# A change to a kernel

A Trainium2 kernel in raw Bass. Each change is traced through the code before it is run; then its result is given, and at the end why.

## The inputs

From the reference program:

~~~python
kernel_name = 'mk_flamingo_gated_d1_seqx_r8_33a254'
~~~

The reference program's inputs, by name, type and shape:

~~~text
x: float32 [16, 128, 256]
ctx_2048: float32 [16, 128, 256]
g_xattn: float32 [1]
g_ffn: float32 [1]
L0_xattn_ssm_kernel: float32 [16, 256]
L0_xattn_D: float32 [16]
L0_ffn_Wg: float32 [256, 8]
L0_ffn_W1: float32 [8, 256, 352]
L0_ffn_W3: float32 [8, 256, 352]
L0_ffn_W2: float32 [8, 352, 256]
L0_ffn_sw1: float32 [256, 352]
L0_ffn_sw3: float32 [256, 352]
L0_ffn_sw2: float32 [352, 256]
~~~

## The kernel

This version passes the check below. Parts that the changes do not touch are left out, as marked.

~~~python
from contextlib import ExitStack
import concourse.bass as bass
from concourse import mybir
F32 = mybir.dt.float32
F32R = mybir.dt.float32r
I32 = mybir.dt.int32
ALU = mybir.AluOpType
ACT = mybir.ActivationFunctionType
AX_X = mybir.AxisListType.X
P = 128
B, CH, L = 16, 128, 256
DH = 8
H = CH // DH
BLK = L // P
NG = 4
GB = B // NG
PL = BLK * GB
NPL = 36
KVH = NPL * PL
QPL = 12
CW = QPL * PL
E, HID, CAP = 8, 352, B * CH // 8
KPAD = L + P - 1
HC = (0, 128, HID - 128)
AGAIN = 2 * 128 - HC[2]
GUW, DW = 2 * 2 * HID, 3 * L
ROW = L + 2
EPS = 1e-5
UNITS = H // 2
CONV = NG * UNITS
XRING, BRING = 3, 3
F0_SLOT = 17
OUT_OF_RANGE = 4096.0
SHARED_USES = 31
SLOTS = F0_SLOT + SHARED_USES
SPLIT_SLOTS = {0: 12, 1: 18}
WIDE_USES = CONV + 2 - F0_SLOT
SGS = 3
LAG = 2
PRODS = 3
POOL_UNITS = (1, 3, 5)
def by_pool(s):
    return s % UNITS in POOL_UNITS
def pool_slots(s):
    return sum(by_pool(k) for k in range(s + 1))
def wait_products(eng, s, by_dve, by_gpsimd):
    if by_pool(s):
        eng.wait_ge(by_gpsimd, pool_slots(s))
    else:
        eng.wait_ge(by_dve, s + 1 - pool_slots(s))
STEPS = {
# ... lines 52 to 55 left out
PREPARING = ("ln1_stats", "ln1_scale", "ln1_apply", "turn_q")
def due(step, s):
    g, late = divmod(s - STEPS[step], UNITS)
    g += 1 if step in PREPARING else -1
    low = 1 if step in PREPARING else 0
    return g if late == 0 and low <= g < NG else -1
def kv_due(s):
    g, u = divmod(s, UNITS)
    return (g + 1, u // 2) if u % 2 == 0 and g + 1 < NG else (-1, 0)
def transposing_uses():
    uses = [("q", 0, 0), ("q", 0, 1)]
    for s in range(SLOTS):
        for what, step, parts in (("r", "residual", 2), ("q", "turn_q", 2), ("xT", "turn_xT", 2),
                                  ("logits", "logits", 1), ("pos", "places", 1)):
            if due(step, s) >= 0:
                uses += [(what, due(step, s), k) for k in range(parts)]
    uses += [("xe", e, 0) for e in range(E)]
    return uses
TP = transposing_uses()
TP_AT = {use: n for n, use in enumerate(TP)}
BY_ACT = {"q": True, "xT": False, "xe": False, "r": False, "logits": False, "pos": False}
def feed_forward_uses():
    uses = []
    for n in range(16):
        uses += [("gu", n, 0), ("gu", n, 1)]
        if n > 0:
            uses += [("y", n - 1, 0)]
        uses += [("gu", n, 2)]
    return uses + [("y", 15, 0)]
FU = feed_forward_uses()
FU_AT = {use: n for n, use in enumerate(FU)}
GU_SEQ = [use for use in FU if use[0] == "gu"]
GU_NUM = {use: n for n, use in enumerate(GU_SEQ)}
def rounding_due(n):
    if n == len(FU) - 1:
        return len(GU_SEQ) - 1
    return GU_NUM[FU[n]] - 1 if FU[n][0] == "gu" else -1
def weight_set(blk):
    return max(0, blk - 7)
def build(nc, x, ctxt, kpad, skip_d, g_x, g_f, wg, w1, w3, w2, sw1, sw3, sw2, out):
    xd = nc.dram_tensor("xd_scratch", (E * CAP, ROW), F32, kind="Internal").ap()
    base = nc.dram_tensor("base_scratch", (B * CH, L), F32, kind="Internal").ap()
    out_rows = out.rearrange("b c l -> (b c) l")
    with ExitStack() as ctx:
        def sb(name, shape, dt=F32):
            return ctx.enter_context(nc.sbuf_tensor(name, shape, dt))
        def sem(name):
            return ctx.enter_context(nc.semaphore(name))
# ... lines 104 to 106 left out
        kv = sb("kv", [P, 2, H * KVH])
# ... lines 108 to 116 left out
        wgh = sb("wgh", [P, 2, E], F32R)
        wgl = sb("wgl", [P, 2, E], F32R)
        w_gu = sb("w_gu", [P, GUW])
        w_d = sb("w_d", [P, DW])
        wh_gu = sb("wh_gu", [P, 2, GUW], F32R)
        wl_gu = sb("wl_gu", [P, 2, GUW], F32R)
        wh_d = sb("wh_d", [P, 2, DW], F32R)
        wl_d = sb("wl_d", [P, 2, DW], F32R)
        sg = sb("sg", [P, SGS, 256])
        hTh = sb("hTh", [P, 2, 3, 256], F32R)
        hTl = sb("hTl", [P, 2, 3, 256], F32R)
        stats = sb("stats", [P, GB, 6])
        mv = sb("mv", [P, GB, 2])
        veps = sb("veps", [P, GB])
# ... lines 131 to 158 left out
        after, o = kv[:, 0, :], 0
        xe = after[:, o:o + XRING * 2 * ROW].rearrange("p (i t n) -> p i t n", i=XRING, t=2)
        o += XRING * 2 * ROW
        bg = after[:, o:o + BRING * 2 * L].rearrange("p (i t n) -> p i t n", i=BRING, t=2)
        o += BRING * 2 * L
        fin = after[:, o:o + 4 * L].rearrange("p (i t n) -> p i t n", i=2, t=2)
        w_gu2, w_d2 = kv[:, 1, 0:GUW], kv[:, 1, GUW:GUW + DW]
        tok = sb("tok", [P, E, 2], I32)
        tv = sb("tv", [P, 2])
        z = [ctx.enter_context(nc.psum_tensor(f"z{i}", [P, 2, 512], F32)) for i in range(2)]
        fb = [ctx.enter_context(nc.psum_tensor(f"fb{i}", [P, 512], F32)) for i in range(2)]
        tp = [ctx.enter_context(nc.psum_tensor(f"tp{i}", [P, 512], F32)) for i in range(2)]
# ... lines 171 to 173 left out
        toep_in = [sem(f"toep_in{k}") for k in range(4)]
        small_in = sem("small_in")
        weights_in = [sem(f"weights_in{w}") for w in range(2)]
        wg_high = sem("wg_high")
        wg_low = sem("wg_low")
        w_high = sem("w_high")
        w_low_dve = sem("w_low_dve")
        w_low_pool = sem("w_low_pool")
        xd_zeroed = sem("xd_zeroed")
        pool_consts = sem("pool_consts")
        dve_consts = sem("dve_consts")
# ... lines 185 to 202 left out
        f_ready = sem("f_ready")
        silu_done = sem("silu_done")
        x_high = sem("x_high")
        h_high = sem("h_high")
        h_low = sem("h_low")
        f_free = sem("f_free")
        shifted = sem("shifted")
        exp_done = sem("exp_done")
# ... lines 211 to 222 left out
        def view(t, off, dims, parts=P):
            a = t[:]
            row = a.ap[0][0]
            return bass.AP(a.tensor, a.offset + off, [[row, parts], *dims])
        def tp_wait(eng, n):
            if n >= 2:
                by_act = BY_ACT[TP[n - 2][0]]
                count = sum(BY_ACT[TP[k][0]] == by_act for k in range(n - 1))
                eng.wait_ge(tp_free_act if by_act else tp_free_dve, count)
        def f_bank(n):
            if n < WIDE_USES:
                return fb[n % 2][:, :], n - 2
            m = n - WIDE_USES + WIDE_USES % 2
            k = m % 6
            bank = fb[k][:, :] if k < 2 else z[(k - 2) // 2][:, k % 2, :]
            if m < 2:
                return bank, n - 2
            return bank, (n - 6 if m >= 6 else None)
        def plain(ap):
            return ap.bitcast(F32)
        def as_loaded(w):
            if w >= 2 and w % 2 == 0:
                return w_gu2, w_d2, weights_in[1], 64 * (w // 2)
            return w_gu[:, :], w_d[:, :], weights_in[0], 64 * ((w + 1) // 2 + 1)
        def turned(n):
            return sum(use[0] in ("xT", "xe") for use in TP[:n + 1])
        def wait_high(eng, w, part):
            eng.wait_ge(w_high, 2 * w + part + 1)
        def weights_split(eng, w):
            eng.wait_ge(w_low_dve, 2 * w + 2)
            eng.wait_ge(w_low_pool, w + 1)
        norms = [("ln1", 0)]
        for s in range(SLOTS):
            norms += [(what, due(what + "_stats", s)) for what in ("ln1", "ln2") if due(what + "_stats", s) >= 0]
        NORM_AT = {what: n for n, what in enumerate(norms)}
        def norm_read(eng, n):
            what, g = norms[n]
            eng.wait_ge(xn_done if what == "ln1" else xrow_done, g + 1)
        def load_rows(sp, e):
            if e == 0:
                for i in range(2):
                    sp.wait_ge(scattered[i], 16 * B // 2)
            if e >= XRING:
                sp.wait_ge(tp_ready, TP_AT[("xe", e - XRING, 0)] + 1)
                sp.wait_ge(tok_done, e - XRING + 1)
                sp.wait_ge(f_free, FU_AT[("y", 8 + e - XRING, 0)] + 1)
            sp.dma_start(xe[:, e % XRING, :, :],
                         xd[e * CAP:(e + 1) * CAP, :].rearrange("(t p) n -> p t n", p=P)).then_inc(xe_in[e % XRING], 16)
        def kv_planes(g, c, o, a, dims_kv, dims_ct):
            return (view(kv, (g % 2) * H * KVH + 4 * c * KVH + o, [[KVH, 4], *dims_kv]),
                    view(ct, (g % 2) * H * CW + 4 * c * CW + a, [[CW, 4], *dims_ct]))
        def kv_products(eng, g, c, first, done):
            n = 4 - first
            dst, left = kv_planes(g, c, 64 * first, 0, [[64, n], [1, 64]], [[0, n], [1, 64]])
            _, right = kv_planes(g, c, 0, PL * first, [], [[PL, n], [1, 64]])
            eng.tensor_tensor(dst, left, right, ALU.mult)
            dst, left = kv_planes(g, c, 256, 0, [[1, 32]], [[1, 32]])
            _, right = kv_planes(g, c, 0, 32, [], [[1, 32]])
            eng.tensor_tensor(dst, left, right, ALU.mult).then_inc(done, 1)
        def kv_place_free(eng, g):
            eng.wait_ge(ctx_in[g], 16)
            if g >= 2:
                eng.wait_ge(z_ready, UNITS * (g - 1))
# ... lines 286 to 289 left out
            def mul(o, zo, qo, od, zd, qd):
                return eng.tensor_tensor(view(prod, p0 + o, [[512, 2], *od]), view(src, zc + zo, [[stride, 2], *zd]),
                                         view(qr, q0 + qo, [[CW, 2], *qd]), ALU.mult)
# ... lines 293 to 299 left out
        def _(sp):
            def load_ctx(g):
                if g >= 2:
                    sp.wait_ge(kv_pool, 4 * (g - 2) + 3)
                    sp.wait_ge(kv_square, 4 * (g - 2) + 3)
                    if g == 2:
                        sp.wait_ge(kv_dve, 1)
                sp.dma_start(ct[:, g % 2, :], ctxt[g]).then_inc(ctx_in[g], 16)
            def load_x(g):
                sp.dma_start(x_sb[:, GB * g:GB * (g + 1), :],
                             x[GB * g:GB * (g + 1)].rearrange("b c l -> c b l")).then_inc(x_in[g], 16)
            def load_toeplitz(k):
                src = bass.AP(kpad.tensor, kpad.offset + 4 * k * KPAD, [[1, P], [KPAD, 4], [1, L]])
                sp.dma_start(toep[:, 4 * k:4 * k + 4, :], src).then_inc(toep_in[k], 16)
            def load_weights(w):
                if w == 2:
                    sp.wait_ge(z_ready, CONV)
                elif w >= 1:
                    weights_split(sp, max(0, w - 2))
                a1, a3, a2 = (sw1, sw3, sw2) if w == 0 else (w1[w - 1], w3[w - 1], w2[w - 1])
                gu, down, done, _ = as_loaded(w)
                for m, a in ((0, a1), (1, a3)):
                    sp.dma_start(gu[:, m * 2 * HID:(m + 1) * 2 * HID].rearrange("p (k n) -> p k n", k=2),
                                 a.rearrange("(k p) n -> p k n", p=P)).then_inc(done, 16)
                sp.dma_start(down[:, 0:2 * L].rearrange("p (k n) -> p k n", k=2),
                             a2[0:256, :].rearrange("(k p) n -> p k n", p=P)).then_inc(done, 16)
                sp.dma_start(down[AGAIN:P, 2 * L:3 * L], a2[256:HID, :]).then_inc(done, 16)
            sp.dma_start(ct[:, 0, 0:4 * CW], ctxt[0, :, 0:4 * CW]).then_inc(ctx_first, 16)
            load_toeplitz(0)
            load_x(0)
# ... lines 330 to 336 left out
            load_ctx(1)
            load_x(1)
            load_weights(0)
            load_x(2)
            load_x(3)
            load_ctx(2)
            sp.wait_ge(dve_consts, 5)
            xd_flat = xd.rearrange("(p q r) n -> q p (r n)", p=P, q=4)
            for k in range(4):
                sp.dma_start(xd_flat[k], zeros).then_inc(xd_zeroed, 16)
            load_ctx(3)
            load_weights(1)
            load_weights(3)
            for n in range(8):
                sp.wait_ge(f_free, FU_AT[("y", n, 0)] + 1)
                for dst in (out, base.rearrange("(b c) l -> b c l", c=CH)):
                    sp.dma_start(dst[2 * n:2 * n + 2].rearrange("b c l -> c b l"),
# ... lines 354 to 356 left out
                if n == 6:
                    for e in range(2):
                        load_rows(sp, e)
            for e in range(2, E):
                load_rows(sp, e)
                if e + 2 <= E:
                    load_weights(e + 2)
            for i in range(2):
                sp.wait_ge(stored[i], 16 * 2 * (E // 2))
        @block.gpsimd
        def _(pool):
            linked = [0]
            def chain(ins):
                linked[0] += 1
                ins.then_inc(plink, 1)
                pool.wait_ge(plink, linked[0])
            def scale_and_bias(n):
                pool.wait_ge(stats_done, n + 1)
                if n >= 1:
                    norm_read(pool, n - 1)
                chain(pool.tensor_tensor(rstd[:, :], veps[:, :], mhalf[:, :], ALU.pow))
                pool.tensor_tensor(nbias[:, :], mneg[:, :], rstd[:, :], ALU.mult).then_inc(rstd_done, 1)
# ... lines 379 to 382 left out
            pool.affine_select(out=anti[:, :], in_=anti[:, :], compare_op=ALU.not_equal, fill=1.0, base=1 - P,
                               pattern=[[1, P]], channel_multiplier=1).then_inc(pool_consts, 1)
            pool.wait_ge(dve_consts, 5)
            kv_place_free(pool, 0)
            kv_products(pool, 0, 1, 1, kv_pool)
# ... lines 388 to 390 left out
            pool.affine_select(out=tri[:, :], in_=ones[:, :], compare_op=ALU.is_ge, fill=0.0, base=-1,
                               pattern=[[1, P]], channel_multiplier=-1).then_inc(pool_consts, 1)
            pool.iota(ebase[:, :, :], pattern=[[0, GB], [CAP, E]], base=0, channel_multiplier=0,
                      allow_small_or_imprecise_dtypes=True).then_inc(pool_consts, 1)
            pool.iota(prio[:, :, :], pattern=[[0, GB], [-1, E]], base=E, channel_multiplier=0,
                      allow_small_or_imprecise_dtypes=True).then_inc(pool_consts, 1)
            def split_up(w):
                wait_high(pool, w, 0)
                up = slice(2 * HID, 4 * HID)
                pool.tensor_tensor(wl_gu[:, w % 2, up], as_loaded(w)[0][:, up], plain(wh_gu[:, w % 2, up]),
                                   ALU.subtract).then_inc(w_low_pool, 1)
            for s in range(SLOTS):
                for what in ("ln1", "ln2"):
# ... lines 404 to 416 left out
                if s == CONV:
                    pool.wait_ge(z_ready, CONV)
                    pool.memset(bg[:, :, :, :], 0.0).then_inc(pool_consts, 1)
                    pool.memset(w_d2[0:AGAIN, 2 * L:3 * L], 0.0).then_inc(pool_consts, 1)
                g = due("scatter", s)
                if g >= 0:
                    if g == 0:
# ... lines 424 to 439 left out
            def gather(e):
                pool.wait_ge(tok_done, e + 1)
                if e == 0:
                    pool.wait_ge(base_stored, 16 * 16)
                    pool.wait_ge(pool_consts, 7)
                if e >= BRING:
                    pool.wait_ge(f_free, FU_AT[("y", 8 + e - BRING, 0)] + 1)
                for t in range(2):
                    pool.indirect_dma_start(
                        out=bg[:, e % BRING, t, :], out_offset=None, in_=base,
                        in_offset=bass.IndirectOffsetOnAxis(ap=tok[:, e, t:t + 1], axis=0),
                        bounds_check=B * CH - 1, oob_is_err=False).then_inc(gathered[e % BRING], 16)
# ... lines 452 to 465 left out
        def _(act):
            def normalise(n, dst, free):
                what, g = norms[n]
                act.wait_ge(rstd_done, n + 1)
                free()
                for b in range(GB):
                    last = act.activation(dst(b), x_sb[:, GB * g + b, :], ACT.Identity,
                                          bias=nbias[:, b:b + 1], scale=rstd[:, b:b + 1])
                last.then_inc(xn_done if what == "ln1" else xrow_done, 1)
            def norm1(g):
                def free():
                    if g >= 1:
                        act.wait_ge(tp_ready, TP_AT[("q", g - 1, 1)] + 1)
                normalise(NORM_AT[("ln1", g)], lambda b: xn[:, b, :], free)
            def norm2(g):
                def free():
                    if g == 1:
                        act.wait_ge(xd_zeroed, 16 * 4)
                    if g >= 2:
                        act.wait_ge(scattered[g % 2], 16 * GB)
                normalise(NORM_AT[("ln2", g)], lambda b: xrow[:, g % 2, b, 0:L], free)
            def squares(g, c):
                kv_place_free(act, g)
                dst, src = kv_planes(g, c, 0, 0, [[1, 64]], [[1, 64]])
                act.activation(dst, src, ACT.Square).then_inc(kv_square, 1)
            def z_copy(s):
                k = pool_slots(s)
                act.wait_ge(z_ready, s + 1)
                if k > 2:
                    act.wait_ge(prods_pool, k - 2)
                act.activation(view(zs, ((k - 1) % 2) * 2 * KVH, [[KVH, 2], [1, KVH]]),
                               z[s % 2][:, :, 0:KVH], ACT.Copy).then_inc(zs_done, 1)
# ... lines 498 to 511 left out
            def xT_high(g):
                if g >= 2:
                    act.wait_ge(f_ready, FU_AT[("gu", 2 * (g - 2) + 1, 2)] + 1)
                for k in range(2):
                    n = TP_AT[("xT", g, k)]
                    act.wait_ge(tp_ready, n + 1)
                    act.activation(xTh[:, g % 2, k, :], tp[n % 2][:, :], ACT.Copy).then_inc(x_high, 1)
            def exponentials(g):
                act.wait_ge(shifted, g + 1)
                if g >= 1:
                    act.wait_ge(gate_done, g)
                act.activation(ex[:, :, :], sh[:, :, :], ACT.Exp).then_inc(exp_done, 1)
            def silu(n):
                kind, blk, c = FU[n]
                if kind != "gu":
                    return
                k = GU_NUM[FU[n]]
                act.wait_ge(f_ready, n + 1)
                if k >= SGS:
                    act.wait_ge(h_low, k - SGS + 1)
                bank, _ = f_bank(n)
                act.activation(sg[:, k % SGS, :], bank[:, 0:256], ACT.Silu).then_inc(silu_done, 1)
            def hidden_high(n):
                k = rounding_due(n)
                if k < 0:
                    return
                _, blk, c = GU_SEQ[k]
                act.wait_ge(f_free, FU_AT[GU_SEQ[k]] + 1)
                if blk >= 2:
                    act.wait_ge(f_ready, FU_AT[("y", blk - 2, 0)] + 1)
                act.activation(hTh[:, blk % 2, c, :], sg[:, k % SGS, :], ACT.Copy).then_inc(h_high, 1)
            def xe_high(e):
                n = TP_AT[("xe", e, 0)]
                act.wait_ge(tp_ready, n + 1)
                act.wait_ge(f_ready, FU_AT[("gu", (5, 7)[e] if e < 2 else 8 + e - 2, 2)] + 1)
                act.activation(xTh[:, e % 2, :, 0:CAP], tp[n % 2][:, :].rearrange("p (k n) -> p k n", k=2),
                               ACT.Copy).then_inc(x_high, 1)
            def weights_high(w, part):
                i = w % 2
                gu, down, done, count = as_loaded(w)
                if part == 0:
                    act.wait_ge(done, count)
                elif w == 2:
                    act.wait_ge(pool_consts, 7)
                if w >= 2:
                    before = w + 7 - 2
                    act.wait_ge(f_ready, FU_AT[("gu", before, 2) if part == 0 else ("y", before, 0)] + 1)
                src, dst = ((gu, wh_gu), (down, wh_d))[part]
                act.activation(dst[:, i, :], src, ACT.Copy).then_inc(w_high, 1)
            act.wait_ge(small_in, 16 * 4)
            act.activation(tg[:, :], gates[:, :], ACT.Tanh).then_inc(tanh_done, 1)
            act.activation(wgh[:, :, :], wg_sb[:, :, :], ACT.Copy).then_inc(wg_high, 1)
            norm1(0)
            for c in range(1, 4):
                squares(0, c)
            q_copy(0)
            for s in range(SLOTS):
                if s < CONV and by_pool(s):
                    z_copy(s)
                if s >= F0_SLOT:
                    silu(s - F0_SLOT)
                    hidden_high(s - F0_SLOT)
                if kv_due(s)[0] >= 0:
                    squares(*kv_due(s))
                if due("ln1_apply", s) >= 0:
# ... lines 577 to 584 left out
                    exponentials(due("exp", s))
                for w in SPLIT_SLOTS:
                    if s == SPLIT_SLOTS[w]:
                        weights_high(w, 0)
                        weights_high(w, 1)
            xe_high(0)
            for n in range(SHARED_USES, len(FU)):
                kind, blk, c = FU[n]
                silu(n)
                hidden_high(n)
                if kind == "gu" and blk + 1 < 16:
                    if c == 0:
                        weights_high(weight_set(blk) + 1, 0)
                    elif c == 1:
                        xe_high(blk + 1 - 8)
                    else:
                        weights_high(weight_set(blk) + 1, 1)
        @block.vector
        def _(dve):
            linked = [0]
            def chain(ins):
                linked[0] += 1
                ins.then_inc(link, 1)
                dve.wait_ge(link, linked[0])
# ... lines 609 to 620 left out
            def products(s):
                dve.wait_ge(z_ready, s + 1)
                dve.wait_ge(q_done, s // UNITS + 1)
                if s >= PRODS:
                    dve.wait_ge(reduced, s - PRODS + 1)
                multiply(dve, s, z[s % 2], 0, 512).then_inc(prods, 1)
            def add_terms(s):
                g, u = divmod(s, UNITS)
                wait_products(dve, s, prods, prods_pool)
                if g >= 2 and u == 0:
                    dve.wait_ge(tp_ready, TP_AT[("r", g - 2, 1)] + 1)
                o = (g % 2) * H * 64 + 2 * u * 64
                dve.tensor_reduce(view(r_sb, o, [[64, 2], [1, 64]]),
                                  view(prod, (s % PRODS) * 1024, [[512, 2], [1, 64], [64, 8]]),
                                  AX_X, ALU.add).then_inc(reduced, 1)
            def first_residual(g):
                for k in range(2):
                    n = TP_AT[("r", g, k)]
                    dve.wait_ge(tp_ready, n + 1)
                    if g == 0 and k == 0:
                        dve.wait_ge(tanh_done, 1)
                    xb = x_sb[:, GB * g + 2 * k:GB * g + 2 * k + 2, :].rearrange("p b l -> p (b l)")
                    ins = dve.scalar_tensor_tensor(out=xb, in0=tp[n % 2][:, :], scalar=tg[:, 0:1], in1=xb,
                                                   op0=ALU.mult, op1=ALU.add)
                    ins.then_inc(tp_free_dve, 1)
                dve.wait_ge(tp_free_dve, sum(not BY_ACT[k[0]] for k in TP[:n + 1]))
            def bcast(t):
                return view(t, 0, [[1, GB], [0, E]])
# ... lines 649 to 671 left out
            def gate(g):
                dve.wait_ge(exp_done, g + 1)
                chain(dve.tensor_reduce(se[:, :], ex[:, :, :], AX_X, ALU.add))
                chain(dve.reciprocal(gp[:, :], se[:, :]))
                if g == 1:
                    dve.wait_ge(xd_zeroed, 16 * 4)
                if g >= 2:
                    dve.wait_ge(scattered[g % 2], 16 * GB)
                dve.tensor_scalar(xrow[:, g % 2, :, L], gp[:, :], tg[:, 1:2], None,
                                  ALU.mult).then_inc(gate_done, 1)
# ... lines 682 to 693 left out
            def feed_forward(n):
                kind, blk, c = FU[n]
                bank, _ = f_bank(n)
                if kind == "gu":
                    k = GU_NUM[FU[n]]
                    dve.wait_ge(silu_done, k + 1)
                    dve.tensor_tensor(sg[:, k % SGS, :], bank[:, 256:512], sg[:, k % SGS, :],
                                      ALU.mult).then_inc(f_free, 1)
                elif blk < 8:
                    dve.wait_ge(f_ready, n + 1)
                    xb = x_sb[:, 2 * blk:2 * blk + 2, :].rearrange("p b l -> p (b l)")
                    dve.scalar_tensor_tensor(out=xb, in0=bank, scalar=tg[:, 1:2], in1=xb,
                                             op0=ALU.mult, op1=ALU.add).then_inc(f_free, 1)
                else:
                    e = blk - 8
                    dve.wait_ge(f_ready, n + 1)
                    dve.wait_ge(gathered[e % BRING], 32 * (e // BRING + 1))
                    if e >= 2:
                        dve.wait_ge(stored[e % 2], 32 * (e // 2))
                    for t in range(2):
                        ins = dve.scalar_tensor_tensor(
                            out=fin[:, e % 2, t, :], in0=bank[:, t * L:(t + 1) * L],
                            scalar=xe[:, e % XRING, t, L:L + 1], in1=bg[:, e % BRING, t, :],
                            op0=ALU.mult, op1=ALU.add)
                    ins.then_inc(f_free, 1)
            def turned_low(what, g, k, place):
                n = TP_AT[(what, g, k)]
                dve.wait_ge(x_high, turned(n))
                if what == "xT":
                    src, high, low = tp[n % 2][:, :], xTh[:, place, k, :], xTl[:, place, k, :]
                else:
                    src = tp[n % 2][:, :].rearrange("p (k n) -> p k n", k=2)
                    high, low = xTh[:, place, :, 0:CAP], xTl[:, place, :, 0:CAP]
                dve.tensor_tensor(low, src, plain(high), ALU.subtract).then_inc(tp_free_dve, 1)
            def hidden_low(n):
                k = rounding_due(n)
                if k < 0:
                    return
                _, blk, c = GU_SEQ[k]
                dve.wait_ge(h_high, k + 1)
                if blk >= 2:
                    dve.wait_ge(f_ready, FU_AT[("y", blk - 2, 0)] + 1)
                dve.tensor_tensor(hTl[:, blk % 2, c, :], sg[:, k % SGS, :], plain(hTh[:, blk % 2, c, :]),
                                  ALU.subtract).then_inc(h_low, 1)
            def weights_low(w, part):
                wait_high(dve, w, part)
                i = w % 2
                gu, down, _, _ = as_loaded(w)
                raw, high, low, cols = ((gu, wh_gu, wl_gu, slice(0, 2 * HID)), (down, wh_d, wl_d, slice(0, DW)))[part]
                dve.tensor_tensor(low[:, i, cols], raw[:, cols], plain(high[:, i, cols]),
                                  ALU.subtract).then_inc(w_low_dve, 1)
            def tokens_of_slots(e):
                dve.wait_ge(xe_in[e % XRING], 16 * (e // XRING + 1))
                v = xe[:, e % XRING, :, L + 1]
                chain(dve.tensor_scalar(tv[:, :], v, 0.0, OUT_OF_RANGE, ALU.is_equal, ALU.mult))
                ins = dve.scalar_tensor_tensor(out=tok[:, e, :], in0=tv[:, :], scalar=-1.0, in1=v,
                                               op0=ALU.add, op1=ALU.add)
                ins.then_inc(tok_done, 1)
                dve.wait_ge(tok_done, e + 1)
            dve.memset(mhalf[:, :], -0.5).then_inc(dve_consts, 1)
            dve.memset(ones[:, :], 1.0).then_inc(dve_consts, 1)
            dve.memset(zeros, 0.0).then_inc(dve_consts, 1)
            dve.memset(acc[:, 0, :], 0.0).then_inc(dve_consts, 1)
            dve.memset(w_d[0:AGAIN, 2 * L:3 * L], 0.0).then_inc(dve_consts, 1)
            dve.wait_ge(dve_consts, 5)
            def add_skip(k):
                dve.wait_ge(toep_in[k], 16)
                for h in range(4 * k, 4 * k + 4):
                    dve.scalar_tensor_tensor(out=toep[:, h, 0:P], in0=anti[:, :], scalar=d_bc[:, h:h + 1],
                                             in1=toep[:, h, 0:P], op0=ALU.mult, op1=ALU.add).then_inc(diag_added, 1)
# ... lines 764 to 767 left out
            dve.wait_ge(small_in, 16 * 4)
            dve.wait_ge(pool_consts, 2)
            for k in range(4):
                add_skip(k)
            dve.wait_ge(wg_high, 1)
            dve.tensor_tensor(wgl[:, :, :], wg_sb[:, :, :], plain(wgh[:, :, :]), ALU.subtract).then_inc(wg_low, 1)
            for s in range(SLOTS):
                if s < CONV and not by_pool(s):
                    products(s)
                if LAG <= s < CONV + LAG:
                    add_terms(s - LAG)
                if s >= F0_SLOT:
                    feed_forward(s - F0_SLOT)
                    hidden_low(s - F0_SLOT)
                if due("residual", s) >= 0:
                    first_residual(due("residual", s))
                if due("ln1_stats", s) >= 0:
# ... lines 785 to 796 left out
                        turned_low("xT", due("turn_xT", s), k, due("turn_xT", s) % 2)
                for w in SPLIT_SLOTS:
                    if s == SPLIT_SLOTS[w]:
                        weights_low(w, 0)
                        weights_low(w, 1)
            turned_low("xe", 0, 0, 0)
            tokens_of_slots(0)
            for n in range(SHARED_USES, len(FU)):
                kind, blk, c = FU[n]
                if n == len(FU) - 1:
                    hidden_low(n)
                feed_forward(n)
                if n < len(FU) - 1:
                    hidden_low(n)
                if kind == "gu" and blk + 1 < 16:
                    if c == 0:
                        weights_low(weight_set(blk) + 1, 0)
                    elif c == 1:
                        turned_low("xe", blk + 1 - 8, 0, (blk + 1) % 2)
                        tokens_of_slots(blk + 1 - 8)
                    else:
                        weights_low(weight_set(blk) + 1, 1)
        @block.tensor
        def _(pe):
            def convolve(s):
                g, u = divmod(s, UNITS)
                c = u // 2
                if g == 0 and c == 0:
                    pe.wait_ge(kv_dve, 1)
                else:
                    pe.wait_ge(kv_pool, 4 * g + c)
                    pe.wait_ge(kv_square, 4 * g + c)
                if g == 0:
                    pe.wait_ge(diag_added, 2 * u + 2)
                if s >= 2:
                    wait_products(pe, s - 2, prods, zs_done)
                for k in range(2):
                    h = 2 * u + k
                    o = (g % 2) * H * KVH + h * KVH
                    pe.matmul(view(z[s % 2], k * 512 + GB, [[PL, NPL], [1, GB]]), toep[:, h, P:2 * P],
                              view(kv, o, [[PL, NPL], [1, GB]]), start=True, stop=False,
                              skip_group_check=True)
                    mm = pe.matmul(z[s % 2][:, k, 0:KVH], toep[:, h, 0:P], view(kv, o, [[1, KVH]]),
                                   start=False, stop=True, skip_group_check=True)
                mm.then_inc(z_ready, 1)
            def turn_q(g):
                pe.wait_ge(xn_done, g + 1)
                for k in range(BLK):
                    n = TP_AT[("q", g, k)]
                    tp_wait(pe, n)
                    for b in range(GB):
                        mm = pe.transpose(tp[n % 2][:, b * P:(b + 1) * P], xn[:, b, k * P:(k + 1) * P], ident[:, :])
                    mm.then_inc(tp_ready, 1)
            def turn_r(g):
                pe.wait_ge(reduced, UNITS * (g + 1))
                for k in range(2):
                    n = TP_AT[("r", g, k)]
                    tp_wait(pe, n)
                    for j in range(2 * BLK):
                        b, blk = 2 * k + j // BLK, j % BLK
                        src = view(r_sb, (g % 2) * H * 64 + blk * GB + b, [[PL, CH]])
                        mm = pe.transpose(tp[n % 2][:, j * P:(j + 1) * P], src, ident[:, :])
                    mm.then_inc(tp_ready, 1)
            def turn_xT(g):
                pe.wait_ge(xrow_done, g + 1)
                for k in range(2):
                    n = TP_AT[("xT", g, k)]
                    tp_wait(pe, n)
                    for b in range(GB):
                        mm = pe.transpose(tp[n % 2][:, b * P:(b + 1) * P],
                                          xrow[:, g % 2, b, k * P:(k + 1) * P], ident[:, :])
                    mm.then_inc(tp_ready, 1)
            def wait_xT(g):
                pe.wait_ge(tp_free_dve, sum(not BY_ACT[k[0]] for k in TP[:TP_AT[("xT", g, 1)] + 1]))
# ... lines 871 to 893 left out
            def feed_forward(n):
                kind, blk, c = FU[n]
                bank, before = f_bank(n)
                if before is None:
                    for s in (CONV - 2, CONV - 1):
                        wait_products(pe, s, prods, zs_done)
                elif before >= 0:
                    pe.wait_ge(f_free, before + 1)
                w = weight_set(blk)
                i = w % 2
                if kind == "gu":
                    if c == 0:
                        if blk < 8:
                            wait_xT(blk // 2)
                        else:
                            pe.wait_ge(tp_free_dve, sum(not BY_ACT[k[0]] for k in TP[:TP_AT[("xe", blk - 8, 0)] + 1]))
                        pe.wait_ge(w_low_dve, 2 * w + 1)
                        pe.wait_ge(w_low_pool, w + 1)
                    place = (blk // 2) % 2 if blk < 8 else blk % 2
                    first = (blk % 2) * 256 if blk < 8 else 0
                    for m in range(2):
                        for k in range(2):
                            col = (m * 2 + k) * HID + HC[c]
                            for j, (wt, xt) in enumerate(((wh_gu, xTh), (wl_gu, xTh), (wh_gu, xTl))):
                                mm = pe.matmul(bank[:, m * 256:(m + 1) * 256], wt[:, i, col:col + P],
                                               xt[:, place, k, first:first + 256],
                                               start=(k == 0 and j == 0), stop=(k == 1 and j == 2))
                    mm.then_inc(f_ready, 1)
                else:
                    pe.wait_ge(h_high, GU_NUM[("gu", blk, 2)] + 1)
                    pe.wait_ge(h_low, GU_NUM[("gu", blk, 2)] + 1)
                    pe.wait_ge(w_low_dve, 2 * w + 2)
                    for t in range(2):
                        for c in range(3):
                            for j, (ht, wt) in enumerate(((hTh, wh_d), (hTl, wh_d), (hTh, wl_d))):
                                mm = pe.matmul(bank[:, t * L:(t + 1) * L], ht[:, blk % 2, c, t * P:(t + 1) * P],
                                               wt[:, i, c * L:(c + 1) * L],
                                               start=(c == 0 and j == 0), stop=(c == 2 and j == 2))
                    mm.then_inc(f_ready, 1)
            def turn_xe(e):
                n = TP_AT[("xe", e, 0)]
                tp_wait(pe, n)
                pe.wait_ge(xe_in[e % XRING], 16 * (e // XRING + 1))
                for k in range(2):
                    for t in range(2):
                        mm = pe.transpose(tp[n % 2][:, k * CAP + t * P:k * CAP + (t + 1) * P],
                                          xe[:, e % XRING, t, k * P:(k + 1) * P], ident[:, :])
                mm.then_inc(tp_ready, 1)
            pe.wait_ge(pool_consts, 1)
            convolve(0)
            turn_q(0)
# ... lines 945 to 973 left out
def kernel(**inputs):
    import concourse.bacc as bacc
    from concourse.bass_utils import run_bass_kernel_spmd
    nc = bacc.Bacc("TRN2", target_bir_lowering=False, num_devices=1)
    arrays = lay_out(inputs)
    args = [nc.dram_tensor(name, v.shape, F32, kind="ExternalInput").ap() for name, v in arrays.items()]
    out = nc.dram_tensor("out", (B, CH, L), F32, kind="ExternalOutput").ap()
    build(nc, *args, out)
    r = run_bass_kernel_spmd(nc, [arrays], core_ids=[0])
    return r.results[0]["out"]
~~~

## The check

Each version is built for the chip and then run in the instruction-level simulator with its race detector on. The run must end, and the outputs must be finite and agree with the reference within bounds. A version can fail by a data race, a semaphore race, a deadlock, NaN or inf, wrong values, a read of memory that it has not written, or a refusal by the build. The simulator fills memory that was never written with NaN and refuses most reads of bytes that still belong to an earlier tile. The race detector takes semaphore waits and drains, with what follows from them, as order. Queue order serves between TensorE's matmuls and transposes, except in the row-tile case below; on another engine it does not order a compute instruction's write after an earlier compute instruction's read, whatever the distance. It also counts as data races, when nothing orders them, two engines on one PSUM bank and 32-partition quadrant, reads included; two matmuls from different row tiles of one tiling mode into one bank and quadrant; and two Pool instructions in which different Q7 cores both read or both write the same 16 partitions, the cores being counted from each operand's start partition. A wait on an engine's compute instruction covers its earlier compute instructions. Most reads of SBUF or PSUM bytes last written under another tensor's name are refused, padding included.

## Change 1, to the kernel above

~~~diff
--- before.py
+++ after.py
@@ -86,10 +86,6 @@
 FU_AT = {use: n for n, use in enumerate(FU)}
 GU_SEQ = [use for use in FU if use[0] == "gu"]
 GU_NUM = {use: n for n, use in enumerate(GU_SEQ)}
-def rounding_due(n):
-    if n == len(FU) - 1:
-        return len(GU_SEQ) - 1
-    return GU_NUM[FU[n]] - 1 if FU[n][0] == "gu" else -1
 def weight_set(blk):
     return max(0, blk - 7)
 def build(nc, x, ctxt, kpad, skip_d, g_x, g_f, wg, w1, w3, w2, sw1, sw3, sw2, out):
@@ -117,14 +113,11 @@
         wgh = sb("wgh", [P, 2, E], F32R)
         wgl = sb("wgl", [P, 2, E], F32R)
         w_gu = sb("w_gu", [P, GUW])
-        w_d = sb("w_d", [P, DW])
+        w_d = sb("w_d", [P, 2, DW])
         wh_gu = sb("wh_gu", [P, 2, GUW], F32R)
         wl_gu = sb("wl_gu", [P, 2, GUW], F32R)
-        wh_d = sb("wh_d", [P, 2, DW], F32R)
-        wl_d = sb("wl_d", [P, 2, DW], F32R)
         sg = sb("sg", [P, SGS, 256])
-        hTh = sb("hTh", [P, 2, 3, 256], F32R)
-        hTl = sb("hTl", [P, 2, 3, 256], F32R)
+        hT = sb("hT", [P, 2, 3, 256])
         stats = sb("stats", [P, GB, 6])
         mv = sb("mv", [P, GB, 2])
         veps = sb("veps", [P, GB])
@@ -162,7 +155,7 @@
         bg = after[:, o:o + BRING * 2 * L].rearrange("p (i t n) -> p i t n", i=BRING, t=2)
         o += BRING * 2 * L
         fin = after[:, o:o + 4 * L].rearrange("p (i t n) -> p i t n", i=2, t=2)
-        w_gu2, w_d2 = kv[:, 1, 0:GUW], kv[:, 1, GUW:GUW + DW]
+        w_gu2 = kv[:, 1, 0:GUW]
         tok = sb("tok", [P, E, 2], I32)
         tv = sb("tv", [P, 2])
         z = [ctx.enter_context(nc.psum_tensor(f"z{i}", [P, 2, 512], F32)) for i in range(2)]
@@ -174,6 +167,7 @@
         toep_in = [sem(f"toep_in{k}") for k in range(4)]
         small_in = sem("small_in")
         weights_in = [sem(f"weights_in{w}") for w in range(2)]
+        down_in = [sem(f"down_in{i}") for i in range(2)]
         wg_high = sem("wg_high")
         wg_low = sem("wg_low")
         w_high = sem("w_high")
@@ -203,8 +197,6 @@
         f_ready = sem("f_ready")
         silu_done = sem("silu_done")
         x_high = sem("x_high")
-        h_high = sem("h_high")
-        h_low = sem("h_low")
         f_free = sem("f_free")
         shifted = sem("shifted")
         exp_done = sem("exp_done")
@@ -242,15 +234,16 @@
             return ap.bitcast(F32)
         def as_loaded(w):
             if w >= 2 and w % 2 == 0:
-                return w_gu2, w_d2, weights_in[1], 64 * (w // 2)
-            return w_gu[:, :], w_d[:, :], weights_in[0], 64 * ((w + 1) // 2 + 1)
+                return w_gu2, weights_in[1], 32 * (w // 2)
+            return w_gu[:, :], weights_in[0], 32 * ((w + 1) // 2 + 1)
         def turned(n):
             return sum(use[0] in ("xT", "xe") for use in TP[:n + 1])
-        def wait_high(eng, w, part):
-            eng.wait_ge(w_high, 2 * w + part + 1)
         def weights_split(eng, w):
-            eng.wait_ge(w_low_dve, 2 * w + 2)
+            eng.wait_ge(w_low_dve, w + 1)
             eng.wait_ge(w_low_pool, w + 1)
+        def hidden_free(eng, blk):
+            if blk >= 2:
+                eng.wait_ge(f_ready, FU_AT[("y", blk - 2, 0)] + 1)
         norms = [("ln1", 0)]
         for s in range(SLOTS):
             norms += [(what, due(what + "_stats", s)) for what in ("ln1", "ln2") if due(what + "_stats", s) >= 0]
@@ -317,13 +310,15 @@
                 elif w >= 1:
                     weights_split(sp, max(0, w - 2))
                 a1, a3, a2 = (sw1, sw3, sw2) if w == 0 else (w1[w - 1], w3[w - 1], w2[w - 1])
-                gu, down, done, _ = as_loaded(w)
+                gu, done, _ = as_loaded(w)
                 for m, a in ((0, a1), (1, a3)):
                     sp.dma_start(gu[:, m * 2 * HID:(m + 1) * 2 * HID].rearrange("p (k n) -> p k n", k=2),
                                  a.rearrange("(k p) n -> p k n", p=P)).then_inc(done, 16)
-                sp.dma_start(down[:, 0:2 * L].rearrange("p (k n) -> p k n", k=2),
-                             a2[0:256, :].rearrange("(k p) n -> p k n", p=P)).then_inc(done, 16)
-                sp.dma_start(down[AGAIN:P, 2 * L:3 * L], a2[256:HID, :]).then_inc(done, 16)
+                if w >= 2:
+                    sp.wait_ge(f_ready, FU_AT[("y", w + 7 - 2, 0)] + 1)
+                sp.dma_start(w_d[:, w % 2, 0:2 * L].rearrange("p (k n) -> p k n", k=2),
+                             a2[0:256, :].rearrange("(k p) n -> p k n", p=P)).then_inc(down_in[w % 2], 16)
+                sp.dma_start(w_d[AGAIN:P, w % 2, 2 * L:3 * L], a2[256:HID, :]).then_inc(down_in[w % 2], 16)
             sp.dma_start(ct[:, 0, 0:4 * CW], ctxt[0, :, 0:4 * CW]).then_inc(ctx_first, 16)
             load_toeplitz(0)
             load_x(0)
@@ -395,7 +390,7 @@
             pool.iota(prio[:, :, :], pattern=[[0, GB], [-1, E]], base=E, channel_multiplier=0,
                       allow_small_or_imprecise_dtypes=True).then_inc(pool_consts, 1)
             def split_up(w):
-                wait_high(pool, w, 0)
+                pool.wait_ge(w_high, w + 1)
                 up = slice(2 * HID, 4 * HID)
                 pool.tensor_tensor(wl_gu[:, w % 2, up], as_loaded(w)[0][:, up], plain(wh_gu[:, w % 2, up]),
                                    ALU.subtract).then_inc(w_low_pool, 1)
@@ -417,7 +412,6 @@
                 if s == CONV:
                     pool.wait_ge(z_ready, CONV)
                     pool.memset(bg[:, :, :, :], 0.0).then_inc(pool_consts, 1)
-                    pool.memset(w_d2[0:AGAIN, 2 * L:3 * L], 0.0).then_inc(pool_consts, 1)
                 g = due("scatter", s)
                 if g >= 0:
                     if g == 0:
@@ -441,7 +435,7 @@
                 pool.wait_ge(tok_done, e + 1)
                 if e == 0:
                     pool.wait_ge(base_stored, 16 * 16)
-                    pool.wait_ge(pool_consts, 7)
+                    pool.wait_ge(pool_consts, 6)
                 if e >= BRING:
                     pool.wait_ge(f_free, FU_AT[("y", 8 + e - BRING, 0)] + 1)
                 for t in range(2):
@@ -528,36 +522,21 @@
                 k = GU_NUM[FU[n]]
                 act.wait_ge(f_ready, n + 1)
                 if k >= SGS:
-                    act.wait_ge(h_low, k - SGS + 1)
+                    act.wait_ge(f_free, FU_AT[GU_SEQ[k - SGS]] + 1)
                 bank, _ = f_bank(n)
                 act.activation(sg[:, k % SGS, :], bank[:, 0:256], ACT.Silu).then_inc(silu_done, 1)
-            def hidden_high(n):
-                k = rounding_due(n)
-                if k < 0:
-                    return
-                _, blk, c = GU_SEQ[k]
-                act.wait_ge(f_free, FU_AT[GU_SEQ[k]] + 1)
-                if blk >= 2:
-                    act.wait_ge(f_ready, FU_AT[("y", blk - 2, 0)] + 1)
-                act.activation(hTh[:, blk % 2, c, :], sg[:, k % SGS, :], ACT.Copy).then_inc(h_high, 1)
             def xe_high(e):
                 n = TP_AT[("xe", e, 0)]
                 act.wait_ge(tp_ready, n + 1)
                 act.wait_ge(f_ready, FU_AT[("gu", (5, 7)[e] if e < 2 else 8 + e - 2, 2)] + 1)
                 act.activation(xTh[:, e % 2, :, 0:CAP], tp[n % 2][:, :].rearrange("p (k n) -> p k n", k=2),
                                ACT.Copy).then_inc(x_high, 1)
-            def weights_high(w, part):
-                i = w % 2
-                gu, down, done, count = as_loaded(w)
-                if part == 0:
-                    act.wait_ge(done, count)
-                elif w == 2:
-                    act.wait_ge(pool_consts, 7)
+            def weights_high(w):
+                gu, done, count = as_loaded(w)
+                act.wait_ge(done, count)
                 if w >= 2:
-                    before = w + 7 - 2
-                    act.wait_ge(f_ready, FU_AT[("gu", before, 2) if part == 0 else ("y", before, 0)] + 1)
-                src, dst = ((gu, wh_gu), (down, wh_d))[part]
-                act.activation(dst[:, i, :], src, ACT.Copy).then_inc(w_high, 1)
+                    act.wait_ge(f_ready, FU_AT[("gu", w + 7 - 2, 2)] + 1)
+                act.activation(wh_gu[:, w % 2, :], gu, ACT.Copy).then_inc(w_high, 1)
             act.wait_ge(small_in, 16 * 4)
             act.activation(tg[:, :], gates[:, :], ACT.Tanh).then_inc(tanh_done, 1)
             act.activation(wgh[:, :, :], wg_sb[:, :, :], ACT.Copy).then_inc(wg_high, 1)
@@ -570,7 +549,6 @@
                     z_copy(s)
                 if s >= F0_SLOT:
                     silu(s - F0_SLOT)
-                    hidden_high(s - F0_SLOT)
                 if kv_due(s)[0] >= 0:
                     squares(*kv_due(s))
                 if due("ln1_apply", s) >= 0:
@@ -585,20 +563,16 @@
                     exponentials(due("exp", s))
                 for w in SPLIT_SLOTS:
                     if s == SPLIT_SLOTS[w]:
-                        weights_high(w, 0)
-                        weights_high(w, 1)
+                        weights_high(w)
             xe_high(0)
             for n in range(SHARED_USES, len(FU)):
                 kind, blk, c = FU[n]
                 silu(n)
-                hidden_high(n)
                 if kind == "gu" and blk + 1 < 16:
                     if c == 0:
-                        weights_high(weight_set(blk) + 1, 0)
+                        weights_high(weight_set(blk) + 1)
                     elif c == 1:
                         xe_high(blk + 1 - 8)
-                    else:
-                        weights_high(weight_set(blk) + 1, 1)
         @block.vector
         def _(dve):
             linked = [0]
@@ -697,7 +671,8 @@
                 if kind == "gu":
                     k = GU_NUM[FU[n]]
                     dve.wait_ge(silu_done, k + 1)
-                    dve.tensor_tensor(sg[:, k % SGS, :], bank[:, 256:512], sg[:, k % SGS, :],
+                    hidden_free(dve, blk)
+                    dve.tensor_tensor(hT[:, blk % 2, c, :], bank[:, 256:512], sg[:, k % SGS, :],
                                       ALU.mult).then_inc(f_free, 1)
                 elif blk < 8:
                     dve.wait_ge(f_ready, n + 1)
@@ -725,23 +700,11 @@
                     src = tp[n % 2][:, :].rearrange("p (k n) -> p k n", k=2)
                     high, low = xTh[:, place, :, 0:CAP], xTl[:, place, :, 0:CAP]
                 dve.tensor_tensor(low, src, plain(high), ALU.subtract).then_inc(tp_free_dve, 1)
-            def hidden_low(n):
-                k = rounding_due(n)
-                if k < 0:
-                    return
-                _, blk, c = GU_SEQ[k]
-                dve.wait_ge(h_high, k + 1)
-                if blk >= 2:
-                    dve.wait_ge(f_ready, FU_AT[("y", blk - 2, 0)] + 1)
-                dve.tensor_tensor(hTl[:, blk % 2, c, :], sg[:, k % SGS, :], plain(hTh[:, blk % 2, c, :]),
-                                  ALU.subtract).then_inc(h_low, 1)
-            def weights_low(w, part):
-                wait_high(dve, w, part)
-                i = w % 2
-                gu, down, _, _ = as_loaded(w)
-                raw, high, low, cols = ((gu, wh_gu, wl_gu, slice(0, 2 * HID)), (down, wh_d, wl_d, slice(0, DW)))[part]
-                dve.tensor_tensor(low[:, i, cols], raw[:, cols], plain(high[:, i, cols]),
-                                  ALU.subtract).then_inc(w_low_dve, 1)
+            def weights_low(w):
+                dve.wait_ge(w_high, w + 1)
+                gate_cols = slice(0, 2 * HID)
+                dve.tensor_tensor(wl_gu[:, w % 2, gate_cols], as_loaded(w)[0][:, gate_cols],
+                                  plain(wh_gu[:, w % 2, gate_cols]), ALU.subtract).then_inc(w_low_dve, 1)
             def tokens_of_slots(e):
                 dve.wait_ge(xe_in[e % XRING], 16 * (e // XRING + 1))
                 v = xe[:, e % XRING, :, L + 1]
@@ -754,7 +717,7 @@
             dve.memset(ones[:, :], 1.0).then_inc(dve_consts, 1)
             dve.memset(zeros, 0.0).then_inc(dve_consts, 1)
             dve.memset(acc[:, 0, :], 0.0).then_inc(dve_consts, 1)
-            dve.memset(w_d[0:AGAIN, 2 * L:3 * L], 0.0).then_inc(dve_consts, 1)
+            dve.memset(w_d[0:AGAIN, :, 2 * L:3 * L], 0.0).then_inc(dve_consts, 1)
             dve.wait_ge(dve_consts, 5)
             def add_skip(k):
                 dve.wait_ge(toep_in[k], 16)
@@ -778,7 +741,6 @@
                     add_terms(s - LAG)
                 if s >= F0_SLOT:
                     feed_forward(s - F0_SLOT)
-                    hidden_low(s - F0_SLOT)
                 if due("residual", s) >= 0:
                     first_residual(due("residual", s))
                 if due("ln1_stats", s) >= 0:
@@ -797,25 +759,18 @@
                         turned_low("xT", due("turn_xT", s), k, due("turn_xT", s) % 2)
                 for w in SPLIT_SLOTS:
                     if s == SPLIT_SLOTS[w]:
-                        weights_low(w, 0)
-                        weights_low(w, 1)
+                        weights_low(w)
             turned_low("xe", 0, 0, 0)
             tokens_of_slots(0)
             for n in range(SHARED_USES, len(FU)):
                 kind, blk, c = FU[n]
-                if n == len(FU) - 1:
-                    hidden_low(n)
                 feed_forward(n)
-                if n < len(FU) - 1:
-                    hidden_low(n)
                 if kind == "gu" and blk + 1 < 16:
                     if c == 0:
-                        weights_low(weight_set(blk) + 1, 0)
+                        weights_low(weight_set(blk) + 1)
                     elif c == 1:
                         turned_low("xe", blk + 1 - 8, 0, (blk + 1) % 2)
                         tokens_of_slots(blk + 1 - 8)
-                    else:
-                        weights_low(weight_set(blk) + 1, 1)
         @block.tensor
         def _(pe):
             def convolve(s):
@@ -907,7 +862,7 @@
                             wait_xT(blk // 2)
                         else:
                             pe.wait_ge(tp_free_dve, sum(not BY_ACT[k[0]] for k in TP[:TP_AT[("xe", blk - 8, 0)] + 1]))
-                        pe.wait_ge(w_low_dve, 2 * w + 1)
+                        pe.wait_ge(w_low_dve, w + 1)
                         pe.wait_ge(w_low_pool, w + 1)
                     place = (blk // 2) % 2 if blk < 8 else blk % 2
                     first = (blk % 2) * 256 if blk < 8 else 0
@@ -920,15 +875,12 @@
                                                start=(k == 0 and j == 0), stop=(k == 1 and j == 2))
                     mm.then_inc(f_ready, 1)
                 else:
-                    pe.wait_ge(h_high, GU_NUM[("gu", blk, 2)] + 1)
-                    pe.wait_ge(h_low, GU_NUM[("gu", blk, 2)] + 1)
-                    pe.wait_ge(w_low_dve, 2 * w + 2)
+                    pe.wait_ge(f_free, FU_AT[("gu", blk, 2)] + 1)
+                    pe.wait_ge(down_in[i], 32 * (w // 2 + 1))
                     for t in range(2):
                         for c in range(3):
-                            for j, (ht, wt) in enumerate(((hTh, wh_d), (hTl, wh_d), (hTh, wl_d))):
-                                mm = pe.matmul(bank[:, t * L:(t + 1) * L], ht[:, blk % 2, c, t * P:(t + 1) * P],
-                                               wt[:, i, c * L:(c + 1) * L],
-                                               start=(c == 0 and j == 0), stop=(c == 2 and j == 2))
+                            mm = pe.matmul(bank[:, t * L:(t + 1) * L], hT[:, blk % 2, c, t * P:(t + 1) * P],
+                                           w_d[:, i, c * L:(c + 1) * L], start=(c == 0), stop=(c == 2))
                     mm.then_inc(f_ready, 1)
             def turn_xe(e):
                 n = TP_AT[("xe", e, 0)]
~~~

### Trace

1. Hunks in order.
 - `rounding_due` goes.
 - `w_d` becomes `[P, 2, DW]`. `wh_d`, `wl_d`, `hTh`, `hTl` go; `hT` (F32, `[P,2,3,256]`) arrives.
 - `w_d2` goes; `down_in[0..1]` arrives; `h_high`, `h_low` go.
 - `as_loaded` returns three values, with counts in 32s. `weights_split` waits `w_low_dve` w+1. `hidden_free` is new.
 - `load_weights`: down DMAs go to `w_d[:, w % 2]`, behind a new `f_ready` wait for w >= 2.
 - Pool: `split_up` waits `w_high` w+1, the `w_d2` memset goes, and `gather` waits `pool_consts` 6.
 - ACT: `silu` waits `f_free`; `hidden_high` goes; `weights_high` loses its part.
 - DVE: the gu product goes to `hT`; `hidden_low` goes; `weights_low` loses its part; the memset covers both halves of `w_d`.
 - PE: gu waits `w_low_dve` w+1. y waits `f_free` and `down_in`, then runs 6 fp32 matmuls.

2. Space and operands. DW = 768, so `w_d` grows by 3072 bytes per partition and `hT` takes 6144. Removed are `wh_d` and `wl_d` (6144 each) and `hTh` and `hTl` (6144 each), so use shrinks. The y matmul takes `hT[:, blk % 2, c, t*128:...]` as 128 columns of F32 and `w_d[:, i, c*256:...]` as 256 moving columns of F32, both in SBUF. Its output of 256 fp32 is half a bank. The Trainium skill bounds a matmul output by one 2 KiB bank, and this fits.

3. Are all bytes of `w_d` written before y reads them? HC = (0, 128, 224) and AGAIN = 256 - 224 = 32. Chunks 0 and 1 come from the first down DMA. Chunk 2 rows 32..127 come from `a2[256:HID]`, which is 96 rows. Rows 0..31 of both halves come from `dve.memset(w_d[0:AGAIN, :, 2 * L:3 * L], 0.0)`. PE's y waits `f_free`, a DVE increment that covers the earlier memset. The duplicated hidden rows 224..255 meet zeros, so the arithmetic stands.

4. Counts. `weights_in[0]`: w=0 needs 32, w=1 needs 32*2 = 64, w=3 needs 96. Two DMAs of 16 per load give exactly that. `weights_in[1]`: w=2 needs 32 and w=4 needs 64. `down_in[i]`: w=0 and w=1 need 32, w=2 and w=3 need 64. `w_high` and `w_low_dve` now rise once per set, and every waiter asks w+1. `pool_consts` loses one increment and its gather threshold falls by one.

5. Does dropping `h_low` free `sg` too early? For k=3, `silu` waits `f_free >= FU_AT[GU_SEQ[0]] + 1`. That increment sits on the DVE product that reads `sg[:, 0]`, and it is now the only reader. The write of `hT[:, blk % 2]` for blk=2 waits `FU_AT[("y", 0, 0)] + 1` on `f_ready`, the last reader of that half. y of block n waits `f_free` of `("gu", n, 2)`, which precedes it in FU, so neither a race nor a cycle arises among PE, ACT and DVE here.

6. Now the SP queue, where the new wait was put. The printed order is `load_weights(0)`, later `load_ctx(3)`, `load_weights(1)`, `load_weights(3)`, then `for n in range(8):` with the stores, and only at `if n == 6:` the calls `load_rows(sp, 0)` and `load_rows(sp, 1)`. For w=0 and w=1 the branch `if w >= 2` is not taken. Is w=3 safe?

7. w=3: `weights_split(sp, 1)` wants `w_low_dve >= 2` and `w_low_pool >= 2`. Set 1 is split from slot 18 on, after its own load, so nothing circular appears there. Two gu DMAs are issued into `w_gu`. Then `sp.wait_ge(f_ready, FU_AT[("y", w + 7 - 2, 0)] + 1)` names block 3 + 5 = 8. FU index: gu 0 has 3 uses with no y, and every later block adds 4, with y(n-1) third. Block 9 starts at 3 + 8*4 = 35, so y(8) is at 37 and the wait is `f_ready >= 38`. Each FU use increments `f_ready` once.

8. What does PE need to reach 38? gu(8, 0) is at FU index 3 + 7*4 = 31, so at least 32 increments require it. Its code for blk = 8 is `pe.wait_ge(tp_free_dve, ... TP_AT[("xe", 0, 0)] ...)`. The last of those increments comes from `turned_low("xe", 0, 0, 0)`, which waits `x_high` from `xe_high(0)`. That one waits `tp_ready` for `("xe", 0, 0)`, produced by `turn_xe(0)`, which opens with `pe.wait_ge(xe_in[0], 16)`.

9. Who raises `xe_in[0]`? Only the DMA in `load_rows(sp, 0)`, on this same SP queue, inside the loop that follows `load_weights(3)`. Could the sequencer pass over the wait? No: the Trainium skill says DMA engines do not wait on semaphores, and any wait happens on the issuing sequencer before dispatch. Everything behind it stays unissued. The cycle is therefore SP wait for y(8) -> gu(8,0) -> split xe(0) -> `turn_xe(0)` -> `xe_in[0]` -> `load_rows(0)` -> the SP wait.

10. Might left-out lines break it? The lines near 330 come before `load_ctx(1)`, when no row has been scattered, and `load_rows` for e=0 needs `scattered`. The printed place for e = 0 and 1 is at n == 6. `load_rows` is called again only for e from 2. The placement of `turn_xe` in the hidden PE lines does not matter, since gu(8,0) itself needs the result. The old code waited only `weights_split(1)` on SP at this point and left the y(8) wait to ACT in `weights_high(3, 1)`, so SP went on.

11. Remaining places. For w=4 and up, `load_weights(e + 2)` follows `load_rows(e)` and waits y(9) for w=4. `load_rows(3)` then sits behind it, and its safety depends on where `turn_xe(3)` lies in left-out lines. That is not needed for the verdict. The buffer ordering itself (w=3 overwrites half 1, which y(8) reads) is right; only its place in the queue closes the cycle.

12. Weighing: no race, unwritten read or build refusal was found earlier. The cycle in step 9 lies on every schedule and depends only on program order of SP. SP should stop after the two gu DMAs of set 3, PE before block 8, and no output store in the following loop is issued. The forecast is a deadlock.

Verdict before the run: it deadlocks (chance of passing: 2 in 100).

### Result

The version deadlocked.

~~~text
DeadlockException: Deadlock detected!
simulate(): machine quiescent with 17 timeline(s) still parked — deadlock:
  Core 0: SP waits for PE, PE waits for SP.
  Core 0: SP is stuck at I-94 (DMACopy, kernel.py:319): f_ready (Sem144) is 31 and must be >= 38. PE I-2702 (Matmult, kernel.py:873) would add 1, but comes 17 instructions after I-2683, where PE is stuck; 32 more instructions would add to it.
  Core 0: PE is stuck at I-2683 (Matmult, kernel.py:891): xe_in0 (Sem159) is 0 and must be >= 16. SP I-125 (DMACopy, kernel.py:262) would add 16, but comes 21 instructions after I-94, where SP is st
~~~

## Trying a fix

Step 9 found this cycle: SP at I-94 wants `f_ready` 38, y(8), for set 3; PE at I-2683 wants `xe_in0` 16, which I-125 in `load_rows` would add. The last message line is cut. Set 2's y(7) wait likely closes the same cycle, so both down loads move.

~~~diff
--- before.py
+++ after.py
@@ -305,4 +305,11 @@
                 src = bass.AP(kpad.tensor, kpad.offset + 4 * k * KPAD, [[1, P], [KPAD, 4], [1, L]])
                 sp.dma_start(toep[:, 4 * k:4 * k + 4, :], src).then_inc(toep_in[k], 16)
+            def load_down(w):
+                a2 = sw2 if w == 0 else w2[w - 1]
+                if w >= 2:
+                    sp.wait_ge(f_ready, FU_AT[("y", w + 7 - 2, 0)] + 1)
+                sp.dma_start(w_d[:, w % 2, 0:2 * L].rearrange("p (k n) -> p k n", k=2),
+                             a2[0:256, :].rearrange("(k p) n -> p k n", p=P)).then_inc(down_in[w % 2], 16)
+                sp.dma_start(w_d[AGAIN:P, w % 2, 2 * L:3 * L], a2[256:HID, :]).then_inc(down_in[w % 2], 16)
             def load_weights(w):
                 if w == 2:
@@ -310,14 +317,11 @@
                 elif w >= 1:
                     weights_split(sp, max(0, w - 2))
-                a1, a3, a2 = (sw1, sw3, sw2) if w == 0 else (w1[w - 1], w3[w - 1], w2[w - 1])
+                a1, a3 = (sw1, sw3) if w == 0 else (w1[w - 1], w3[w - 1])
                 gu, done, _ = as_loaded(w)
                 for m, a in ((0, a1), (1, a3)):
                     sp.dma_start(gu[:, m * 2 * HID:(m + 1) * 2 * HID].rearrange("p (k n) -> p k n", k=2),
                                  a.rearrange("(k p) n -> p k n", p=P)).then_inc(done, 16)
-                if w >= 2:
-                    sp.wait_ge(f_ready, FU_AT[("y", w + 7 - 2, 0)] + 1)
-                sp.dma_start(w_d[:, w % 2, 0:2 * L].rearrange("p (k n) -> p k n", k=2),
-                             a2[0:256, :].rearrange("(k p) n -> p k n", p=P)).then_inc(down_in[w % 2], 16)
-                sp.dma_start(w_d[AGAIN:P, w % 2, 2 * L:3 * L], a2[256:HID, :]).then_inc(down_in[w % 2], 16)
+                if w < 2:
+                    load_down(w)
             sp.dma_start(ct[:, 0, 0:4 * CW], ctxt[0, :, 0:4 * CW]).then_inc(ctx_first, 16)
             load_toeplitz(0)
@@ -355,6 +359,8 @@
             for e in range(2, E):
                 load_rows(sp, e)
+                load_down(e)
                 if e + 2 <= E:
                     load_weights(e + 2)
+            load_down(E)
             for i in range(2):
                 sp.wait_ge(stored[i], 16 * 2 * (E // 2))
~~~

For e >= 3, `load_rows(e)` already waits for DVE's y(5 + e), so `load_down(e)` adds no blocking; set 2 follows the loop's y(7) wait, and set 8 follows all row loads. Each load still precedes the waits that need its block, y(w + 7). Counts in `down_in` and buffer order stay, and no space is added. The risk is a value or race fault that the deadlock hid, or a dependence in left-out lines; both look small. Chance of passing: 88 in 100.

The patched version passed the check.

The pass confirms that the deadlock is gone in the simulator; the patched version was not run on a chip. It cures: from row 3 on, `load_rows(e)` already waits for y(5 + e), so little order is added, and each `w_d` half keeps its guard. The call for set 2 is not printed, so its "likely" was a guess, which no run tested alone.

## Why change 1 failed

A semaphore wait in front of a DMA holds back everything later on the issuing queue, so nothing behind it may be needed for the awaited event. The rule comes from the code's queue order and from the Trainium skill: the issuing sequencer holds the wait. In the original kernel SP waited at this place only in `weights_split`, and the y(8) wait sat in ACT's `weights_high(3, 1)`. A chip would hang as well (not run).

The trace in hindsight. Steps 6 to 9 decided it. Two wordings are false: step 8 says `turn_xe(0)` "opens with `pe.wait_ge(xe_in[0], 16)`", but `tp_wait(pe, n)` comes first; step 9 says only the DMA in `load_rows(sp, 0)` raises `xe_in[0]`, but with XRING = 3 the loads of rows 3 and 6 raise it too, later on the same SP queue. The cycle is unaffected by either. Step 11 left open whether w = 4 behind `load_rows(2)` is safe, resting on left-out PE lines. The runs do not settle it: the failing one stops earlier, and the patched version has the y(9) wait behind `load_rows(4)`, which already waits for DVE's y(9).

To carry over. When a wait is put on a queue that issues DMAs, whether it is new or moved from another engine, list everything later on that queue and check that none of it is needed before the awaited event can happen.
